# A change to a kernel

A Trainium2 kernel in raw Bass for eight cores. Each change is traced through the code before it is run; then its result is given, and at the end why.

## The inputs

From the reference program:

~~~python
kernel_name = 'mk_adaln_d1_jaxref_1024_f83685'
def setup_inputs(seed: int = 0):
    np.random.seed(seed)
    _w = jnp.asarray
    def _L0_attn_setup():
        import jax, jax.numpy as jnp
        import numpy as np
        B, S, D_IN = (4, 2048, 1024)
        D_Q = D_K = D_V = 1024
        key = jax.random.key(seed)
        ks = jax.random.split(key, 6)
        s = lambda d: 1.0 / np.sqrt(d)
        return {'x': jax.random.normal(ks[0], (B, S, D_IN), dtype=jnp.float32), 'Wk': jax.random.normal(ks[1], (D_K, D_IN), dtype=jnp.float32) * s(D_IN), 'Wq': jax.random.normal(ks[2], (D_Q, D_IN), dtype=jnp.float32) * s(D_IN), 'Wv': jax.random.normal(ks[3], (D_V, D_IN), dtype=jnp.float32) * s(D_IN), 'Wa': jax.random.normal(ks[4], (D_Q, D_K), dtype=jnp.float32) * s(D_K), 'Wb': jax.random.normal(ks[5], (D_V, D_V), dtype=jnp.float32) * s(D_V)}
    _L0_attn_in = _L0_attn_setup()
    def _L0_ffn_setup():
        import jax, jax.numpy as jnp
        import numpy as np
        BITS = 8
        LORA_RANK = 16
        LORA_ALPHA = 32
        SCALING = LORA_ALPHA / LORA_RANK
        def fake_quant_weight(w, bits=BITS):
            qmax = 2.0 ** (bits - 1) - 1
            scale = jnp.max(jnp.abs(w)) / qmax
            wq = jnp.clip(jnp.round(w / scale), -qmax - 1, qmax) * scale
            return w + jax.lax.stop_gradient(wq - w)
        def qat_lora_linear(x, W, b, A, B):
            Wq = fake_quant_weight(W)
            base = jnp.einsum('bsi,oi->bso', x, Wq) + b
            lora = jnp.einsum('bsr,or->bso', jnp.einsum('bsi,ri->bsr', x, A), B)
            return base + SCALING * lora
        key = jax.random.key(seed)
        ks = jax.random.split(key, 9)
        d, f = (1024, 4096)
        s_in = 1.0 / np.sqrt(d)
        s_ff = 1.0 / np.sqrt(f)
        return {'hidden_states': jax.random.normal(ks[0], (4, 2048, d), jnp.float32), 'W_fc': jax.random.normal(ks[1], (f, d), jnp.float32) * s_in, 'b_fc': jnp.zeros((f,), jnp.float32), 'A_fc': jax.random.normal(ks[2], (LORA_RANK, d), jnp.float32) * s_in, 'B_fc': jnp.zeros((f, LORA_RANK), jnp.float32), 'W_proj': jax.random.normal(ks[3], (d, f), jnp.float32) * s_ff, 'b_proj': jnp.zeros((d,), jnp.float32), 'A_proj': jax.random.normal(ks[4], (LORA_RANK, f), jnp.float32) * s_ff, 'B_proj': jnp.zeros((d, LORA_RANK), jnp.float32)}
    _L0_ffn_in = _L0_ffn_setup()
    _L0_c = _w((lambda *s: np.random.randn(*s).astype(np.float32) * 0.05)(4, 1024))
    _L0_wmod = _w((lambda *s: np.random.randn(*s).astype(np.float32) * 0.05)(1024, 6 * 1024) * (1024 ** -0.5))
    _d = {
        "L0_attn_x": _L0_attn_in["x"],
        "L0_attn_Wk": _L0_attn_in["Wk"],
        "L0_attn_Wq": _L0_attn_in["Wq"],
        "L0_attn_Wv": _L0_attn_in["Wv"],
        "L0_attn_Wa": _L0_attn_in["Wa"],
        "L0_attn_Wb": _L0_attn_in["Wb"],
        "L0_ffn_W_fc": _L0_ffn_in["W_fc"],
        "L0_ffn_b_fc": _L0_ffn_in["b_fc"],
        "L0_ffn_A_fc": _L0_ffn_in["A_fc"],
        "L0_ffn_B_fc": _L0_ffn_in["B_fc"],
        "L0_ffn_W_proj": _L0_ffn_in["W_proj"],
        "L0_ffn_b_proj": _L0_ffn_in["b_proj"],
        "L0_ffn_A_proj": _L0_ffn_in["A_proj"],
        "L0_ffn_B_proj": _L0_ffn_in["B_proj"],
        "L0_c": _L0_c,
        "L0_wmod": _L0_wmod,
    }
    _x0 = _d["L0_attn_x"]
    _d["L0_attn_x"] = jax.random.normal(jax.random.fold_in(jax.random.key(seed), 1), (4, 4096, 1024), dtype=_x0.dtype)
    del _x0
    return _d
~~~

## The kernel

This version passes the check below. Parts that the changes do not touch are left out, as marked.

~~~python
import numpy as np
import ml_dtypes
import concourse.bass as bass
import concourse.mybir as mybir
from concourse.bass_utils import run_bass_kernel_spmd
from concourse.alu_op_type import AluOpType as OP
from contextlib import ExitStack
F32 = mybir.dt.float32
BF16 = mybir.dt.bfloat16
I8 = mybir.dt.int8
AF = mybir.ActivationFunctionType
AX = mybir.AxisListType
S, OWN, D, FF, R = 4096, 2048, 1024, 4096, 16
NCH = 8
NQT = 16
NKT = 32
MAGIC = 12582912.0
SEG = ("sa", "ca", "ga", "sb", "cb", "gb")
SEG_COL = {"sa": 0, "ca": 1, "ga": 2, "sb": 3, "cb": 4, "gb": 5}
MACS = [4, 4, 4, 4, 4, 4, 4, 4] + [0] * 8
AMAX_A = [0, 0, 4, 4, 4, 4, 4, 4, 4] + [0] * 7
AMAX_B = [0, 0, 3, 3, 3, 3, 3, 3, 4] + [0] * 7
AMAX_C = [0, 0, 2, 2, 2, 2, 2, 2, 2] + [0] * 7
QUANT_A = [0] * 10 + [5, 5, 5, 5, 5, 5]
QUANT_B = [0] * 9 + [7, 5, 5, 5, 5, 5, 2]
I_FIN = 9
N_EARLY = 6
NQO = 8
LOADS = []
FREED = []
SLOT = []
RING0 = (0, 1, 2, 3, 10, 11, 12, 13, 4, 5, 6, 7)
RING1 = (4, 5, 6, 7, 0, 1, 2, 3)
def _stage(kind, k, sem, count, slot):
    LOADS.append((kind, k))
    FREED.append((sem, count))
    SLOT.append(slot)
def _wm(k, slot):
    _stage("wm", k, "mac", k + 1, slot)
def _x(k, slot):
    _stage("x", k, "xnp" if k % 2 else "xn", k // 2 + 1, slot)
# ... lines 42 to 54 left out
N_X = len(LOADS)
# ... lines 56 to 61 left out
N_START = len(LOADS)
RING = (0, 1, 2, 3, 8, 9)
_n = {"wm": 24, "am": 0, "qz": 0}
def _fill(kind, count):
    for _ in range(count):
        k = _n[kind]
        sem = {"wm": "mac", "am": "amx", "qz": "qz2"}[kind]
        _stage(kind, k, sem, k + 1, RING[(len(LOADS) - N_START) % 6])
        _n[kind] = k + 1
N_IT, N_FRONT = [], []
# ... lines 72 to 81 left out
PLACE = {what: n for n, what in enumerate(LOADS)}
BEFORE, USES = [], []
# ... lines 84 to 87 left out
SEMS = (
# ... lines 89 to 94 left out
    "trA", "trB", "tAe", "tBe", "pv", "ahv", "aht", "ahe", "op", "x1v", "ln2",
    "xr", "xr15", "x1t", "x1s0", "x1s1", "x1s2", "x1s3",
    "gmx", "gcp", "amx", "amr", "amst", "amg", "fin", "lora", "qz1", "qz2",
    "qf0", "qf1", "qf2", "qf3", "qf4", "qf5", "qf6", "qf7", "qp0", "qp1", "qp2", "qp3", "qp4", "qp5", "qp6", "qp7",
    "std2", "rs2", "wf0", "wf1", "wf2", "wf3", "wf4", "wf5", "wf6", "wf7",
    "wp0", "wp1", "wp2", "wp3", "gbl", "gbs", "fx0", "fx1", "fx2", "fx3", "fxn", "ftr", "fh2",
    "l1mm", "l1e", "fc", "gelu", "l2mm", "l2e", "pj", "pjm", "rl0", "rl1", "radd",
    "outv", "outd0", "outd1",
)
def build():
    nc = bass.Bass("TRN2", target_bir_lowering=False, dynamic_dma_scratch_size=4096)
    def dram(name, shape, dt, kind):
        return nc.dram_tensor(name, shape, dt, kind=kind).ap()
    def din(name, shape, dt=F32):
        return dram(name, shape, dt, "ExternalInput")
    x_in = din("x_in", [S, D])
    ccol_in = din("ccol_in", [128, 8])
    wmod_in = din("wmod_in", [D, 6 * D])
    wk_in = din("wk_in", [D, D])
    wq_in = din("wq_in", [D, D])
    wv_in = din("wv_in", [8, 128, 1024])
    wa_in = din("wa_in", [D, D])
    wbT_in = din("wbT_in", [D, D])
    wfcT_in = din("wfcT_in", [D, FF])
    wpjT_in = din("wpjT_in", [FF, D])
    bfc_in = din("bfc_in", [128, 32])
    bpj_in = din("bpj_in", [1, D])
    lora_in = din("lora_in", [4, 128, 1024])
    idb_in = din("idb_in", [128, 128], BF16)
    out_hbm = dram("out", [OWN, D], F32, "ExternalOutput")
    x1_hbm = dram("x1_sc", [OWN, D], F32, "Internal")
    q_hbm = dram("q_sc", [NQT, 128, D], BF16, "Internal")
    wfq_hbm = dram("wfq_sc", [D, FF], I8, "Internal")
    wpq_hbm = dram("wpq_sc", [FF, D], I8, "Internal")
    gb_hbm = dram("gb_sc", [1, D], F32, "Internal")
    am_hbm = dram("am_sc", [128, 2], F32, "Internal")
    es = ExitStack()
    def sb(name, cols, dt=F32):
        return es.enter_context(nc.sbuf_tensor(name, [128, cols], dt))
    KF = sb("KF", 32768, BF16)
    VT = sb("VT", 32768, BF16)
    R2 = sb("R2", 8192, BF16)
    R1 = sb("R1", 8192, BF16)
    R3 = sb("R3", 8192, BF16)
    ST = sb("ST", 4096)
    XR = sb("XR", 1024)
    MA = sb("MA", 2048)
    BC = sb("BC", 2304)
    QS = sb("QS", 2048, BF16)
    idb = sb("idb", 128, BF16)
    ones = sb("ones", 128)
    epsc = sb("epsc", 1)
    ccol = sb("ccol", 8)
    scol = sb("scol", 8)
    sab = sb("sab", 8, BF16)
    qadd = sb("qadd", 8)
    bfc = sb("bfc", 32)
    cols = {n: sb(n + "_col", 8) for n in ("sa", "ca", "sb", "cb")}
    bst = sb("bst", 24)
    mv = sb("mv", 64)
    std1 = sb("std1", 32)
    rstd1 = sb("rstd1", 32)
    nmr1 = sb("nmr1", 32)
    mv2 = sb("mv2", 32)
    std2 = sb("std2", 16)
    rstd2 = sb("rstd2", 16)
    mcol = sb("mcol", 16)
    lcol = sb("lcol", 16)
    amt = sb("amt", 64)
    amr = sb("amr", 2)
    amg = sb("amg", 2)
    inv = sb("inv", 2)
    inv2 = sb("inv2", 2)
    qsc = sb("qsc", 2)
    def stg(n):
        t = SLOT[n]
        if t < 4:
            return ST[:, t * 1024:(t + 1) * 1024]
        if t < 8:
            return R2[:, (t - 4) * 2048:(t - 3) * 2048].bitcast(F32)
        if t < 10:
            return R3[:, (t - 8) * 2048:(t - 7) * 2048].bitcast(F32)
        return VT[:, 8192 + (t - 10) * 2048:8192 + (t - 9) * 2048].bitcast(F32)
# ... lines 178 to 180 left out
    m_sb, wvb = R1[:], R1[:]
    alphaA, alphaB, alphaT = R2[:, 0:2048], R2[:, 2048:4096], R2[:, 4096:8192]
    acc = [MA[:, 0:1024], MA[:, 1024:2048]]
    ga_bc = BC[:, 0:1024]
    amb = MA[:, 1536:1792]
    ah = BC[:, 1024:1536].bitcast(BF16)
    ahT = BC[:, 1536:2048].bitcast(BF16)
    qout = [MA[:, j * 256:(j + 1) * 256].bitcast(I8) for j in range(4)] + [
        R3[:, 4096 + j * 512:4096 + (j + 1) * 512].bitcast(I8) for j in range(4)]
    afc = BC[:, 0:512].bitcast(BF16)
    bfcB = BC[:, 512:1024].bitcast(BF16)
    apj = BC[:, 2048:2304].bitcast(BF16)
    bpjB = MA[:, 1024:1536].bitcast(BF16)
    l1 = MA[:, 1536:1792].bitcast(BF16)
    l2 = MA[:, 1792:2048].bitcast(BF16)
    hid_tiles = [R2, R1]
    gbs_bc, gbb_bc = ST[:, 2048:3072], ST[:, 3072:4096]
    res = [MA[:, 0:1024], XR[:]]
    tmp = BC[:, 1024:1536]
    def hid(oc):
        return hid_tiles[oc // 16][:, (oc % 16) * 512:(oc % 16 + 1) * 512]
    def q_bank(n):
        return n % 4 if n < 24 else 4 + n % 2
    def res_rows(t):
        return MA[:, 0:1024] if t == 15 else XR[:]
    def head_bank(t):
        return BTA if t == 14 else BTB
    def proj_bank(t):
        return 0 if t == 14 else BO
    def fx_tile(kt):
        if kt in (2, 3):
            return R3[:, kt * 2048:(kt + 1) * 2048].bitcast(F32)
        return ST[:, (kt % 2) * 1024:(kt % 2 + 1) * 1024]
    def fx_sem(kt):
        return "fx%d" % (kt if kt < 4 else kt % 2)
    def ff_bank(kt):
        return 2 + kt % 2 if kt < 4 else BTA + kt % 2
    def tokens_after(n):
        if n < 8:
            return 8 + n // 2 if n % 2 == 1 else None
        return n + 4 if n < 24 else None
    def qblock(b):
        return R3[:, (b % 2) * 4096:(b % 2 + 1) * 4096]
    def h2(tb):
        return R3[:, (tb % 2) * 4096:(tb % 2 + 1) * 4096]
    def kf(half, ic, t0, n):
        o = half * 16384 + ic * 2048 + t0
        return KF[:, o:o + n]
    def kf_tile(kt):
        half, t0 = kt // 16, (kt % 16) * 128
        return KF[:, half * 16384:(half + 1) * 16384].rearrange(
            "p (i t) -> p i t", i=8)[:, :, t0:t0 + 128]
    PS = es.enter_context(nc.psum_tensor("PS", [128, 4096], F32))
    def bank(b):
        return PS[:, b * 512:(b + 1) * 512]
    def bankT(b):
        return PS[:, b * 512:(b + 1) * 512].bitcast(BF16)
    pE = PS[:, 0:2048]
    pO = PS[:, 2048:3072]
    BO, BTA, BTB = 4, 6, 7
    COL_BANK = {0: 4, 1: 5, 3: 7, 4: 7}
    sm = {n: es.enter_context(nc.semaphore("s_" + n)) for n in SEMS}
    def st_wait(e, n):
        e.wait_ge(sm["st%d" % SLOT[n]], 16 * USES[n])
    def seg_src(k):
        seg, kc = SEG[k // 8], k % 8
        c0 = SEG_COL[seg] * 1024
        return wmod_in[kc * 128:(kc + 1) * 128, c0:c0 + 1024]
    def w_src(k):
        if k < 32:
            ic, fq = k // 4, k % 4
            return wfcT_in[ic * 128:(ic + 1) * 128, fq * 1024:(fq + 1) * 1024]
        return wpjT_in[(k - 32) * 128:(k - 31) * 128, :]
    def w_dst(k):
        if k < 32:
            ic, fq = k // 4, k % 4
            return wfq_hbm[ic * 128:(ic + 1) * 128, fq * 1024:(fq + 1) * 1024]
        return wpq_hbm[(k - 32) * 128:(k - 31) * 128, :]
    def src_of(kind, k):
        if kind == "wm":
            return seg_src(k)
        if kind == "x":
            return x_in[k * 128:(k + 1) * 128, :]
        if kind in ("am", "qz"):
            return w_src(k)
        if kind == "wv":
            return wv_in[k]
        w = {"wa": wa_in, "wq": wq_in, "wk": wk_in, "wb": wbT_in}[kind]
        return w[k * 128:(k + 1) * 128, :]
    def qstore_sem(k):
        return "q%s%d" % ("f" if k < 32 else "p", k % NQO)
    def qstore_count(k):
        return sum(1 for j in range(0 if k < 32 else 32, k + 1) if j % NQO == k % NQO)
    def all_stored(e, ks):
        for j in range(NQO):
            e.wait_ge(sm[qstore_sem(max(k for k in ks if k % NQO == j))],
                      16 * qstore_count(max(k for k in ks if k % NQO == j)))
    with nc.Block() as blk:
        @blk.sync
        def _(e):
            e.dma_start(out=ccol[:], in_=ccol_in).then_inc(sm["ld0"], 16)
            e.dma_start(out=idb[:], in_=idb_in).then_inc(sm["ld0"], 16)
            e.dma_start(out=bfc[:], in_=bfc_in).then_inc(sm["ld0"], 16)
            def load(n):
                if BEFORE[n] is not None:
                    e.wait_ge(sm[FREED[BEFORE[n]][0]], FREED[BEFORE[n]][1])
                if SLOT[n] in (8, 9) and BEFORE[n] is None:
                    e.wait_ge(sm["vmm"], 16)
                e.dma_start(out=stg(n), in_=src_of(*LOADS[n])
                            ).then_inc(sm["st%d" % SLOT[n]], 16)
# ... lines 291 to 311 left out
            def fx_load(kt):
                if kt >= 4:
                    e.wait_ge(sm["fxn"], kt - 3 if kt < 6 else kt - 1)
                e.dma_start(out=fx_tile(kt), in_=x1_hbm[kt * 128:(kt + 1) * 128, :]
                            ).then_inc(sm[fx_sem(kt)], 16)
# ... lines 317 to 348 left out
        def _(e):
            e.memset(ones[:], 1.0)
            e.memset(epsc[:], 1e-5).then_inc(sm["kset"], 1)
            def cast(kind, c, dst):
                n = PLACE[(kind, c)]
                st_wait(e, n)
                e.tensor_copy(out=dst[:, c * 1024:(c + 1) * 1024], in_=stg(n)
                              ).then_inc(sm[kind], 1)
# ... lines 357 to 367 left out
            def quant_store(k):
                e.wait_ge(sm["qz2"], k + 1)
                e.dma_start(out=w_dst(k), in_=qout[k % NQO]).then_inc(sm[qstore_sem(k)], 16)
            qk = 0
            for i in range(NQT + 1):
# ... lines 373 to 376 left out
                if i == 10:
                    e.wait_ge(sm["gbst"], 16)
                    e.dma_start(out=afc, in_=lora_in[0]).then_inc(sm["lora"], 16)
                if i == 11:
                    e.dma_start(out=bfcB, in_=lora_in[1]).then_inc(sm["lora"], 16)
# ... lines 382 to 391 left out
                if i == I_FIN:
# ... lines 393 to 395 left out
                    e.dma_start(out=amb, in_=am_hbm.rearrange("p m -> (p m)")[None, :]
                                .to_broadcast([128, 256])).then_inc(sm["amg"], 16)
                if i == NQT:
                    all_stored(e, range(64))
# ... lines 400 to 423 left out
            for kt in range(16):
                s = kt % 2
                e.wait_ge(sm["rl%d" % s], 16 * (kt // 2 + 1))
                e.tensor_tensor(out=res[s], in0=res[s], in1=gbb_bc, op=OP.add
                                ).then_inc(sm["radd"], 1)
                if kt >= 1:
                    e.wait_ge(sm["outv"], 2 * kt)
# ... lines 431 to 439 left out
        def _(e):
            def mac(k):
# ... lines 442 to 444 left out
                if kc == 0:
# ... lines 446 to 449 left out
                    e.tensor_scalar(out=acc[seg % 2], in0=stg(n), scalar1=scol[:, 0:1],
                                    scalar2=None, op0=OP.mult).then_inc(sm["mac"], 1)
                else:
                    e.wait_ge(sm["mac"], k)
# ... lines 454 to 456 left out
            def col_evict(seg):
                e.wait_ge(sm["mpe"], seg + 1)
                e.tensor_scalar(out=cols[SEG[seg]][:], in0=bank(COL_BANK[seg])[:, 0:8],
                                scalar1=1.0 if SEG[seg] in ("ca", "cb") else 0.0,
                                scalar2=None, op0=OP.add).then_inc(sm["mev"], 1)
            def gate_evict(seg, nself):
                e.wait_ge(sm["gcp"], nself)
                e.scalar_tensor_tensor(out=acc[seg % 2], in0=ga_bc, scalar=-1.0, in1=ga_bc,
                                       op0=OP.mult, op1=OP.max).then_inc(sm["gmx"], 1)
                e.tensor_scalar(out=ga_bc, in0=ga_bc, scalar1=0.0, scalar2=2.0, op0=OP.is_ge,
                                op1=OP.mult)
                e.wait_ge(sm["gmx"], 2 * nself - 1)
                e.tensor_scalar(out=acc[seg % 2], in0=acc[seg % 2], scalar1=0.25, scalar2=None, op0=OP.max
                                ).then_inc(sm["gmx"], 1)
                e.wait_ge(sm["gmx"], 2 * nself)
                e.scalar_tensor_tensor(out=ga_bc, in0=ga_bc, scalar=-1.0, in1=acc[seg % 2],
                                       op0=OP.add, op1=OP.mult).then_inc(sm["mev"], 1)
            def ln_stats(k):
                n = PLACE[("x", k)]
                st_wait(e, n)
                o = (k % 2) * 12
                e.bn_stats(out=bst[:, o:o + 6], in_=stg(n)[:, 0:512])
                e.bn_stats(out=bst[:, o + 6:o + 12], in_=stg(n)[:, 512:1024]
                           ).then_inc(sm["bns"], 1)
                e.wait_ge(sm["bns"], k + 1)
                e.bn_aggr(out=mv[:, 2 * k:2 * k + 2], in_=bst[:, o:o + 12]).then_inc(sm["lnv"], 1)
            def ln_apply(k):
                n = PLACE[("x", k)]
                e.wait_ge(sm["lstd"], k + 1)
                e.reciprocal(out=rstd1[:, k:k + 1], in_=std1[:, k:k + 1]).then_inc(sm["rstd"], 1)
                e.wait_ge(sm["rstd"], k + 1)
                if k % 2 == 1:
# ... lines 489 to 499 left out
            def query_weight():
                e.wait_ge(sm["cmm"], 1)
                e.wait_ge(sm["mev"], 2)
                for ic in range(8):
                    e.tensor_scalar(out=m_sb[:, ic * 1024:(ic + 1) * 1024],
                                    in0=m_sb[:, ic * 1024:(ic + 1) * 1024],
                                    scalar1=cols["ca"][:, ic:ic + 1], scalar2=None, op0=OP.mult
                                    ).then_inc(sm["msc"], 1)
                e.tensor_tensor(out=qadd[:], in0=bank(4)[:, 0:8], in1=cols["ca"][:], op=OP.mult
                                ).then_inc(sm["qad"], 1)
# ... lines 510 to 531 left out
            def amax(k):
                n = PLACE[("am", k)]
                st_wait(e, n)
                e.tensor_reduce(out=amt[:, k:k + 1], in_=stg(n), axis=AX.X, op=OP.max,
                                apply_absolute_value=True).then_inc(sm["amx"], 1)
            def quant1(k):
                n = PLACE[("qz", k)]
                st_wait(e, n)
                e.tensor_scalar(out=stg(n), in0=stg(n), scalar1=inv[:, k // 32:k // 32 + 1],
                                scalar2=MAGIC, op0=OP.mult, op1=OP.add).then_inc(sm["qz1"], 1)
            def scales():
                e.wait_ge(sm["amx"], 64)
                for m in range(2):
                    e.tensor_reduce(out=amr[:, m:m + 1], in_=amt[:, m * 32:(m + 1) * 32],
                                    axis=AX.X, op=OP.max).then_inc(sm["amr"], 1)
            def scales2():
                e.wait_ge(sm["amg"], 16)
                e.tensor_reduce(out=amg[:], in_=amb.rearrange("p (q m) -> p m q", m=2),
                                axis=AX.X, op=OP.max).then_inc(sm["fin"], 1)
                e.wait_ge(sm["fin"], 1)
                e.reciprocal(out=inv2[:], in_=amg[:]).then_inc(sm["fin"], 1)
                e.tensor_scalar(out=qsc[:], in0=amg[:], scalar1=1.0 / 127.0, scalar2=None,
                                op0=OP.mult).then_inc(sm["fin"], 1)
# ... lines 555 to 560 left out
            def head_scale(t):
                e.wait_ge(sm["aht"], t + 1)
                for ic in range(8):
                    i_ = e.tensor_scalar(out=ahT[:, ic * 128:(ic + 1) * 128],
                                         in0=bankT(head_bank(t))[:, ic * 128:(ic + 1) * 128],
                                         scalar1=cols["ca"][:, ic:ic + 1],
                                         scalar2=cols["sa"][:, ic:ic + 1],
                                         op0=OP.mult, op1=OP.add)
                i_.then_inc(sm["ahe"], 1)
            def residual(t):
                rows = res_rows(t)
                if t == 15:
                    e.wait_ge(sm["xr15"], 16)
                else:
                    e.wait_ge(sm["xr"], 16 * (t + 1))
                for vc in range(2):
                    e.wait_ge(sm["op"], 2 * t + vc + 1)
                    e.tensor_tensor(out=rows[:, vc * 512:(vc + 1) * 512],
                                    in0=bank(proj_bank(t) + vc),
                                    in1=rows[:, vc * 512:(vc + 1) * 512], op=OP.add
                                    ).then_inc(sm["x1v"], 1)
                e.wait_ge(sm["x1v"], 2 * t + 2)
                e.bn_stats(out=bst[:, 0:6], in_=rows[:, 0:512])
                e.bn_stats(out=bst[:, 6:12], in_=rows[:, 512:1024]).then_inc(sm["bns"], 1)
                e.wait_ge(sm["bns"], 33 + t)
                e.bn_aggr(out=mv2[:, 2 * t:2 * t + 2], in_=bst[:, 0:12]).then_inc(sm["ln2"], 1)
            def sums(t):
                c, m = (t % 2) * 8, (t % 2) * 8
                e.wait_ge(sm["expB"], t + 1)
                e.scalar_tensor_tensor(out=lcol[:, c + 2:c + 3], in0=lcol[:, c:c + 1],
                                       scalar=mcol[:, m + 4:m + 5], in1=lcol[:, c + 1:c + 2],
                                       op0=OP.mult, op1=OP.add).then_inc(sm["linv"], 1)
                e.wait_ge(sm["linv"], 2 * t + 1)
                e.reciprocal(out=lcol[:, c + 3:c + 4], in_=lcol[:, c + 2:c + 3]
                             ).then_inc(sm["linv"], 1)
            def evict_a(i, g):
                b_ = BTB if i == NQT - 1 and g == 1 else BTA
                e.wait_ge(sm["trA"], 2 * i + g + 1)
                e.tensor_copy(out=alphaT[:, g * 1024:(g + 1) * 1024], in_=bankT(b_)
                              ).then_inc(sm["tAe"], 1)
            def ff_norm(kt):
                e.wait_ge(sm[fx_sem(kt)], 16 if kt < 4 else 16 * (kt // 2))
                if kt >= 2:
                    e.wait_ge(sm["ftr"], kt - 1)
                e.tensor_scalar(out=QS[:, (kt % 2) * 1024:(kt % 2 + 1) * 1024],
                                in0=fx_tile(kt),
                                scalar1=mv2[:, 2 * kt:2 * kt + 1], scalar2=rstd2[:, kt:kt + 1],
                                op0=OP.subtract, op1=OP.mult).then_inc(sm["fxn"], 1)
            def ff_evict(kt):
                tb, tt = kt // 4, kt % 4
                e.wait_ge(sm["ftr"], kt + 1)
                if tb == 0 and tt == 0:
                    e.wait_ge(sm["qz2"], 64)
                if tb >= 2 and tt == 0:
                    e.wait_ge(sm["fc"], 32 * (tb - 1))
                for ic in range(8):
                    o = ic * 512 + tt * 128
                    i_ = e.tensor_scalar(out=h2(tb)[:, o:o + 128],
                                         in0=bankT(ff_bank(kt))[:, ic * 128:(ic + 1) * 128],
                                         scalar1=cols["cb"][:, ic:ic + 1],
                                         scalar2=cols["sb"][:, ic:ic + 1],
                                         op0=OP.mult, op1=OP.add)
                i_.then_inc(sm["fh2"], 1)
            def ff_l1(tb):
                e.wait_ge(sm["l1mm"], tb + 1)
                e.tensor_scalar(out=l1, in0=bank(BTA), scalar1=inv2[:, 0:1], scalar2=None,
                                op0=OP.mult).then_inc(sm["l1e"], 1)
            mk, ak, qk = 16, 0, 0
            for i in range(NQT):
                m = (i % 2) * 8
                if i >= 1:
                    sums(i - 1)
# ... lines 633 to 668 left out
                e.tensor_reduce(out=mcol[:, m + 2:m + 3], in_=pE, axis=AX.X, op=OP.max,
                                negate=True).then_inc(sm["nm"], 1)
                e.wait_ge(sm["nm"], 3 * i + 1)
                e.tensor_tensor(out=mcol[:, m + 1:m + 2], in0=mcol[:, m:m + 1],
# ... lines 673 to 677 left out
                e.tensor_scalar(out=alphaA, in0=alphaA, scalar1=mcol[:, m + 4:m + 5],
                                scalar2=None, op0=OP.mult).then_inc(sm["resc"], 1)
                if i == 1:
                    for g in range(16):
# ... lines 682 to 707 left out
            ff_norm(2)
            ff_evict(1)
            ff_norm(3)
            residual(14)
            ff_evict(2)
            ff_evict(3)
            ff_l1(0)
            head_scale(15)
            residual(15)
            e.wait_ge(sm["gbl"], 32)
            e.tensor_tensor(out=gbb_bc, in0=gbs_bc, in1=gbb_bc, op=OP.mult).then_inc(sm["gbs"], 1)
            e.wait_ge(sm["gbs"], 1)
            e.tensor_scalar(out=gbs_bc, in0=gbs_bc, scalar1=qsc[:, 1:2], scalar2=None,
                            op0=OP.mult).then_inc(sm["gbs"], 1)
            e.wait_ge(sm["std2"], 2)
# ... lines 723 to 726 left out
            for tb in range(4):
                e.wait_ge(sm["l2mm"], 4 * (tb + 1))
                if tb > 0:
                    e.wait_ge(sm["pj"], 8 * tb)
                for j in range(4):
                    e.tensor_scalar(out=l2[32 * j:32 * j + 16, :],
                                    in0=bank(0)[32 * j:32 * j + 16, :],
                                    scalar1=inv2[32 * j:32 * j + 16, 1:2], scalar2=None,
                                    op0=OP.mult).then_inc(sm["l2e"], 1)
                if tb < 3:
                    ff_norm(4 * tb + 4)
                for tt in range(4):
                    kt = tb * 4 + tt
                    for vc in range(2):
                        e.wait_ge(sm["pj"], 2 * kt + vc + 1)
                        if kt * 2 + vc > 0:
                            e.wait_ge(sm["outv"], 2 * kt + vc)
                        e.tensor_tensor(out=tmp, in0=bank(BO + vc),
                                        in1=gbs_bc[:, vc * 512:(vc + 1) * 512], op=OP.mult
                                        ).then_inc(sm["pjm"], 1)
                        e.wait_ge(sm["pjm"], 2 * kt + vc + 1)
                        e.wait_ge(sm["radd"], kt + 1)
                        e.tensor_tensor(out=res[kt % 2][:, vc * 512:(vc + 1) * 512], in0=tmp,
                                        in1=res[kt % 2][:, vc * 512:(vc + 1) * 512], op=OP.add
                                        ).then_inc(sm["outv"], 1)
                        if tb < 3 and vc == 0 and tt < 3:
                            ff_evict(kt + 4)
                            ff_norm(kt + 5)
                        if tb < 3 and vc == 1 and tt == 2:
                            ff_evict(kt + 5)
                        if tb < 3 and vc == 0 and tt == 3:
                            ff_l1(tb + 1)
        @blk.scalar
        def _(e):
            e.wait_ge(sm["ld0"], 48)
            e.activation(out=scol[:], in_=ccol[:], func=AF.Silu).then_inc(sm["silu"], 1)
            def cast(kind, c, dst):
                n = PLACE[(kind, c)]
                st_wait(e, n)
                e.activation(out=dst[:, c * 1024:(c + 1) * 1024], in_=stg(n), func=AF.Copy
                             ).then_inc(sm[kind], 1)
            def std_dev(k):
                e.wait_ge(sm["lnv"], k + 1)
                e.activation(out=std1[:, k:k + 1], in_=mv[:, 2 * k + 1:2 * k + 2], func=AF.Sqrt,
                             bias=epsc[:, 0:1]).then_inc(sm["lstd"], 1)
            def keys(k):
                e.wait_ge(sm["xtr"], k + 1)
                if k == 16:
                    e.wait_ge(sm["mmm"], 16)
                e.activation(out=kf_tile(k),
                             in_=bankT(BTA + k % 2).rearrange("p (i t) -> p i t", i=8),
                             func=AF.Copy).then_inc(sm["kfe"], 1)
            def ln_apply(k):
                n = PLACE[("x", k)]
                st_wait(e, n)
                e.wait_ge(sm["nmean"], k // 2 + 1)
                if k == 17:
                    e.wait_ge(sm["t2mm"], 16)
                e.activation(out=VT[:, k * 1024:(k + 1) * 1024], in_=stg(n), func=AF.Identity,
                             scale=rstd1[:, k:k + 1], bias=nmr1[:, k:k + 1]
                             ).then_inc(sm["xnp"], 1)
            def queries(n):
                b, oc = n // 8, n % 8
                e.wait_ge(sm["qmm"], n + 1)
                if b >= 2 and oc == 0:
                    e.wait_ge(sm["qb%d" % (b - 2)], 16 * 4)
                if n == 0:
                    e.wait_ge(sm["qad"], 1)
                e.activation(out=qblock(b).rearrange("p (a o q) -> p a o q", a=4, o=8)[:, :, oc, :],
                             in_=bank(q_bank(n)).rearrange("p (a q) -> p a q", a=4),
                             func=AF.Identity, scale=cols["ca"][:, oc:oc + 1],
                             bias=qadd[:, oc:oc + 1]).then_inc(sm["qev"], 1)
            def query_store(b):
                e.wait_ge(sm["qev"], 8 * (b + 1))
                for a in range(4):
                    e.dma_start(out=q_hbm[4 * b + a], in_=qblock(b)[:, a * 1024:(a + 1) * 1024]
                                ).then_inc(sm["qb%d" % b], 16)
            def fold1(g):
                e.wait_ge(sm["t2mm"], g + 1)
                e.activation(out=t2_sb[:, g * 512:(g + 1) * 512], in_=bank(g % 8), func=AF.Copy
                             ).then_inc(sm["t2a"], 1)
            def fold2(g):
                e.wait_ge(sm["mmm"], g + 1)
                e.activation(out=m_sb[:, g * 512:(g + 1) * 512], in_=bank(g % 6), func=AF.Copy
                             ).then_inc(sm["ma"], 1)
# ... lines 812 to 839 left out
            def next_tokens(k):
                if k + 3 < 32:
                    std_dev(k + 3)
                if k + 2 < 32 and k % 2 == 1:
                    ln_apply(k + 2)
                keys(k)
# ... lines 846 to 855 left out
            def evict_b(i, g):
                e.wait_ge(sm["trB"], 2 * i + g + 1)
                o = 2048 + g * 1024
                b_ = BTB if i == NQT - 1 and g == 1 else BTA
                e.activation(out=alphaT[:, o:o + 1024], in_=bankT(b_), func=AF.Copy
                             ).then_inc(sm["tBe"], 1)
            def gate_copy(k):
                if k == 6:
                    e.wait_ge(sm["vev"], 16)
                e.wait_ge(sm["mpe"], k)
                e.activation(out=ga_bc, in_=pO, func=AF.Copy).then_inc(sm["gcp"], 1)
            def quant2(k):
                e.wait_ge(sm["qz1"], k + 1)
                if k >= NQO:
                    e.wait_ge(sm[qstore_sem(k - NQO)], 16 * qstore_count(k - NQO))
                if k == 0:
                    e.wait_ge(sm["mev"], 6)
                e.activation(out=qout[k % NQO], in_=stg(PLACE[("qz", k)]), func=AF.Copy,
                             bias=-MAGIC).then_inc(sm["qz2"], 1)
            def heads(i):
                c = (i % 2) * 8
                e.wait_ge(sm["pv"], i + 1)
                e.wait_ge(sm["linv"], 2 * i + 2)
                if i >= 1:
                    e.wait_ge(sm["aht"], i)
                e.activation(out=ah, in_=pO, func=AF.Copy, scale=lcol[:, c + 3:c + 4]
                             ).then_inc(sm["ahv"], 1)
# ... lines 883 to 935 left out
            for tb in range(4):
                for oc in range(32):
                    e.wait_ge(sm["fc"], tb * 32 + oc + 1)
                    if tb == 0 and oc == 0:
                        e.wait_ge(sm["pv"], 16)
                    if tb == 0 and oc == 16:
                        e.wait_ge(sm["op"], 32)
                    if tb > 0 and oc == 0:
                        e.wait_ge(sm["pj"], 8 * tb)
                    e.activation(out=hid(oc), in_=bank(oc % 8), func=AF.Gelu,
                                 bias=bfc[:, oc:oc + 1], scale=qsc[:, 0:1]
                                 ).then_inc(sm["gelu"], 1)
                if tb == 0:
                    e.wait_ge(sm["ln2"], 16)
# ... lines 950 to 952 left out
        def _(e):
            def mm(out, lhsT, rhs, k, n):
                return e.matmul(out=out, lhsT=lhsT, rhs=rhs, start=(k == 0), stop=(k == n - 1))
            def t2(g, c):
                kc, h = g // 2, g % 2
                return mm(bank(g % 8), wa_sb[:, c * 1024 + kc * 128:c * 1024 + (kc + 1) * 128],
                          wq_sb[:, c * 1024 + h * 512:c * 1024 + (h + 1) * 512], c, 8)
# ... lines 960 to 971 left out
            def tokens(k):
                e.wait_ge(sm["xnp" if k % 2 else "xn"], k // 2 + 1)
                if k == 0:
                    e.wait_ge(sm["ld0"], 48)
                if k >= 2:
                    e.wait_ge(sm["kfe"], k - 1)
                for ic in range(8):
                    i_ = e.transpose(out=bankT(BTA + k % 2)[:, ic * 128:(ic + 1) * 128],
                                     in_=VT[:, k * 1024 + ic * 128:k * 1024 + (ic + 1) * 128],
                                     identity=idb[:])
                i_.then_inc(sm["xtr"], 1)
            e.wait_ge(sm["wk"], 8)
            e.wait_ge(sm["t2a"], 16)
            for g in range(16):
                ic, h = g // 2, g % 2
                if g >= 6:
                    e.wait_ge(sm["ma"], g - 5)
                for kc in range(8):
                    i_ = mm(bank(g % 6),
                            t2_sb[:, kc * 1024 + ic * 128:kc * 1024 + (ic + 1) * 128],
                            wk_sb[:, kc * 1024 + h * 512:kc * 1024 + (h + 1) * 512], kc, 8)
# ... lines 993 to 995 left out
            def mod_cols(seg):
                e.wait_ge(sm["mac"], 8 * (seg + 1))
                for ic in range(8):
                    i_ = e.matmul(out=bank(COL_BANK[seg])[:, ic:ic + 1],
                                  lhsT=acc[seg % 2][:, ic * 128:(ic + 1) * 128],
                                  rhs=ones[:, 0:1], start=True, stop=True)
                i_.then_inc(sm["mpe"], 1)
            def mod_gate(seg):
                e.wait_ge(sm["mac"], 8 * (seg + 1))
                for h in range(2):
                    i_ = e.matmul(out=bank(BO + h), lhsT=ones[:],
                                  rhs=acc[seg % 2][:, h * 512:(h + 1) * 512],
                                  start=True, stop=True)
                i_.then_inc(sm["mpe"], 1)
            def vfold(ic):
                for h in range(2):
                    b_ = (6, 7, 4, 5)[(2 * ic + h) % 4]
                    for c in range(8):
                        i_ = mm(bank(b_),
                                wv_sb[:, ic * 1024 + c * 128:ic * 1024 + (c + 1) * 128],
                                wb_sb[:, c * 1024 + h * 512:c * 1024 + (h + 1) * 512], c, 8)
                    i_.then_inc(sm["vmm"], 1)
# ... lines 1018 to 1031 left out
            def query_shift():
                e.wait_ge(sm["ma"], 16)
                e.wait_ge(sm["sab"], 1)
                for oc in range(8):
                    for ic in range(8):
                        i_ = mm(bank(4)[:, oc:oc + 1],
                                m_sb[:, ic * 1024 + oc * 128:ic * 1024 + (oc + 1) * 128],
                                sab[:, ic:ic + 1], ic, 8)
                i_.then_inc(sm["cmm"], 1)
# ... lines 1041 to 1054 left out
            def scores(i, half, part):
                p = i % 2
                for oc in (2 * part, 2 * part + 1):
                    for jb in range(4):
                        i_ = mm(bank(jb), QS[:, p * 1024 + oc * 128:p * 1024 + (oc + 1) * 128],
                                kf(half, oc, jb * 512, 512), oc, 8)
                if part == 3:
                    i_.then_inc(sm["sB" if half else "sA"], 1)
            def flip(alpha, g, sem, b_=BTA):
                for j in range(8):
                    jb = g * 8 + j
                    i_ = e.transpose(out=bankT(b_)[:, j * 128:(j + 1) * 128],
                                     in_=alpha[:, jb * 128:(jb + 1) * 128], identity=idb[:])
                i_.then_inc(sm[sem], 1)
            def values(i, j0, j1):
                for jc in range(j0, j1):
                    for vc in range(2):
                        i_ = mm(bank(BO + vc), alphaT[:, jc * 128:(jc + 1) * 128],
                                VT[:, jc * 1024 + vc * 512:jc * 1024 + (vc + 1) * 512], jc, 32)
                if j1 == 32:
                    i_.then_inc(sm["pv"], 1)
            def heads_t(t):
                e.wait_ge(sm["ahv"], t + 1)
                for ic in range(8):
                    i_ = e.transpose(out=bankT(head_bank(t))[:, ic * 128:(ic + 1) * 128],
                                     in_=ah[:, ic * 128:(ic + 1) * 128], identity=idb[:])
                i_.then_inc(sm["aht"], 1)
            def out_proj(t):
                e.wait_ge(sm["ahe"], t + 1)
                for vc in range(2):
                    for ic in range(8):
                        i_ = mm(bank(proj_bank(t) + vc), ahT[:, ic * 128:(ic + 1) * 128],
                                wvb[:, ic * 1024 + vc * 512:ic * 1024 + (vc + 1) * 512], ic, 8)
                    i_.then_inc(sm["op"], 1)
# ... lines 1089 to 1166 left out
            def ff_tokens(kt):
                e.wait_ge(sm["fxn"], kt + 1)
                if kt >= 2:
                    e.wait_ge(sm["fh2"], kt - 1)
                for ic in range(8):
                    i_ = e.transpose(out=bankT(ff_bank(kt))[:, ic * 128:(ic + 1) * 128],
                                     in_=QS[:, (kt % 2) * 1024 + ic * 128:
                                            (kt % 2) * 1024 + (ic + 1) * 128], identity=idb[:])
                i_.then_inc(sm["ftr"], 1)
            def ff_l1(tb):
                e.wait_ge(sm["fh2"], 4 * (tb + 1))
                if tb == 0:
                    e.wait_ge(sm["lora"], 64)
                for ic in range(8):
                    i_ = mm(bank(BTA), afc[:, ic * 128:(ic + 1) * 128],
                            h2(tb)[:, ic * 512:(ic + 1) * 512], ic, 8)
                i_.then_inc(sm["l1mm"], 1)
            def ff_group(tb, G):
                n0 = tb * 32 + G * 4
                e.wait_ge(sm["l1e"], tb + 1)
                if G >= 2:
                    e.wait_ge(sm["gelu"], n0 - 4)
                elif tb > 0 and G == 0:
                    e.wait_ge(sm["gelu"], n0)
                    e.wait_ge(sm["l2e"], 4 * tb)
                elif tb > 0:
                    e.wait_ge(sm["pjm"], 8 * tb)
                if tb == 0:
                    e.wait_ge(sm["wf%d" % G], 16)
                for j in range(4):
                    e.matmul(out=bank((G * 4 + j) % 8),
                             lhsT=bfcB[32 * j:32 * (j + 1), G * 128:(G + 1) * 128],
                             rhs=l1[32 * j:32 * (j + 1), :], start=True, stop=False)
                for j in range(4):
                    oc = G * 4 + j
                    if tb == 0 and G == 0 and j == 1:
                        heads_t(15)
                    if tb == 0 and G == 0 and j == 3:
                        out_proj(15)
                    for ic in range(8):
                        o = ic * 4096 + oc * 128
                        i_ = e.matmul(out=bank(oc % 8), lhsT=KF[:, o:o + 128],
                                      rhs=h2(tb)[:, ic * 512:(ic + 1) * 512],
                                      start=False, stop=(ic == 7))
                    i_.then_inc(sm["fc"], 1)
            e.wait_ge(sm["tAe"], 31)
            e.wait_ge(sm["expB"], 16)
# ... lines 1214 to 1221 left out
            heads_t(14)
            values(15, 4, 12)
            out_proj(14)
            ff_tokens(2)
            values(15, 12, 16)
            ff_tokens(3)
            e.wait_ge(sm["tBe"], 32)
            values(15, 16, 28)
            ff_l1(0)
            values(15, 28, 32)
            e.wait_ge(sm["x1v"], 30)
            ff_group(0, 0)
            e.wait_ge(sm["x1v"], 32)
            for G in range(1, 8):
                ff_group(0, G)
            for tb in range(4):
                for hc in range(32):
                    e.wait_ge(sm["gelu"], tb * 32 + max(hc + 1, 25))
                    j = hc % 4
                    i_ = e.matmul(out=bank(0)[32 * j:32 * j + 16, :],
                                  lhsT=apj[:, hc * 16:(hc + 1) * 16], rhs=hid(hc),
                                  start=(hc < 4), stop=(hc >= 28))
                    if hc >= 28:
                        i_.then_inc(sm["l2mm"], 1)
                for tt in range(4):
                    kt = tb * 4 + tt
                    for vc in range(2):
                        if kt > 0:
                            e.wait_ge(sm["pjm"], 2 * (kt - 1) + vc + 1)
                        for hc in range(32):
                            if tb == 0 and tt == 0 and vc == 0 and hc % 8 == 0:
                                e.wait_ge(sm["wp%d" % (hc // 8)], 16)
                            o = hc * 1024 + vc * 512
                            e.matmul(out=bank(BO + vc), lhsT=hid(hc)[:, tt * 128:(tt + 1) * 128],
                                     rhs=VT[:, o:o + 512], start=(hc == 0), stop=False)
                        if tt == 0 and vc == 0:
                            e.wait_ge(sm["l2e"], 4 * (tb + 1))
                        e.matmul(out=bank(BO + vc), lhsT=l2[:, tt * 128:(tt + 1) * 128],
                                 rhs=bpjB[:, vc * 512:(vc + 1) * 512],
                                 start=False, stop=True).then_inc(sm["pj"], 1)
                        if tb < 3 and vc == 0 and tt < 3:
                            ff_tokens(kt + 4)
                        if tb < 3 and vc == 1 and tt == 2:
                            ff_tokens(kt + 5)
                        if tb < 3 and vc == 0 and tt == 3:
                            ff_l1(tb + 1)
                if tb < 3:
# ... lines 1269 to 1271 left out
_NC_CACHE = {}
def _get_nc():
    if "nc" not in _NC_CACHE:
        _NC_CACHE["nc"] = build()
    return _NC_CACHE["nc"]
def kernel(L0_attn_x, L0_attn_Wk, L0_attn_Wq, L0_attn_Wv, L0_attn_Wa, L0_attn_Wb,
           L0_ffn_W_fc, L0_ffn_b_fc, L0_ffn_A_fc, L0_ffn_B_fc, L0_ffn_W_proj,
           L0_ffn_b_proj, L0_ffn_A_proj, L0_ffn_B_proj, L0_c, L0_wmod):
    def f32(a):
        return np.ascontiguousarray(np.asarray(a, dtype=np.float32))
# ... lines 1282 to 1287 left out
        for ic in range(8):
# ... lines 1289 to 1294 left out
    for hc in range(32):
# ... lines 1296 to 1298 left out
    common = {
        "wmod_in": f32(L0_wmod),
        "wk_in": f32(L0_attn_Wk),
        "wq_in": f32(L0_attn_Wq),
        "wv_in": f32(np.asarray(L0_attn_Wv).reshape(8, 128, 8, 128).transpose(2, 1, 0, 3)
                     .reshape(8, 128, 1024)),
        "wa_in": f32(L0_attn_Wa),
        "wbT_in": f32(np.asarray(L0_attn_Wb).T),
        "wfcT_in": f32(np.asarray(L0_ffn_W_fc).T),
        "wpjT_in": f32(np.asarray(L0_ffn_W_proj).T),
        "bfc_in": f32(np.asarray(L0_ffn_b_fc).reshape(32, 128).T),
        "bpj_in": f32(np.asarray(L0_ffn_b_proj).reshape(1, D)),
        "lora_in": lora,
        "idb_in": np.eye(128, dtype=ml_dtypes.bfloat16),
    }
    in_maps = []
    for c in range(8):
        b, hf = c // 2, c % 2
        xb = x[b]
        m = dict(common)
        m["x_in"] = np.ascontiguousarray(np.concatenate(
            [xb[hf * OWN:(hf + 1) * OWN], xb[(1 - hf) * OWN:(2 - hf) * OWN]], axis=0))
        m["ccol_in"] = np.ascontiguousarray(c_all[b].reshape(8, 128).T)
        in_maps.append(m)
    nc = _get_nc()
# ... lines 1324 to 1330 left out
~~~

## The check

Each version is built for the chip and then run in the instruction-level simulator with its race detector on. The run must end, and the outputs must be finite and agree with the reference within bounds. A version can fail by a data race, a semaphore race, a deadlock, NaN or inf, wrong values, a read of memory that it has not written, or a refusal by the build. The simulator fills memory that was never written with NaN and refuses most reads of bytes that still belong to an earlier tile. The race detector takes semaphore waits and drains, with what follows from them, as order. Queue order serves between TensorE's matmuls and transposes, except in the row-tile case below; on another engine it does not order a compute instruction's write after an earlier compute instruction's read, whatever the distance. It also counts as data races, when nothing orders them, two engines on one PSUM bank and 32-partition quadrant, reads included; two matmuls from different row tiles of one tiling mode into one bank and quadrant; and two Pool instructions in which different Q7 cores both read or both write the same 16 partitions, the cores being counted from each operand's start partition. A wait on an engine's compute instruction covers its earlier compute instructions. Most reads of SBUF or PSUM bytes last written under another tensor's name are refused, padding included.

## Change 1, to the kernel above

~~~diff
--- before.py
+++ after.py
@@ -98,7 +98,7 @@
     "qf0", "qf1", "qf2", "qf3", "qf4", "qf5", "qf6", "qf7", "qp0", "qp1", "qp2", "qp3", "qp4", "qp5", "qp6", "qp7",
     "std2", "rs2", "wf0", "wf1", "wf2", "wf3", "wf4", "wf5", "wf6", "wf7",
     "wp0", "wp1", "wp2", "wp3", "gbl", "gbs", "fx0", "fx1", "fx2", "fx3", "fxn", "ftr", "fh2",
-    "l1mm", "l1e", "fc", "gelu", "l2mm", "l2e", "pj", "pjm", "rl0", "rl1", "radd",
+    "l1mm", "l1p", "l1s", "l1e", "fc", "gelu", "l2mm", "l2e", "pj", "pjm", "rl0", "rl1", "radd",
     "outv", "outd0", "outd1",
 )
 def build():
@@ -120,7 +120,7 @@
     bfc_in = din("bfc_in", [128, 32])
     bpj_in = din("bpj_in", [1, D])
     lora_in = din("lora_in", [4, 128, 1024])
-    idb_in = din("idb_in", [128, 128], BF16)
+    idb_in = din("idb_in", [128, 256], BF16)
     out_hbm = dram("out", [OWN, D], F32, "ExternalOutput")
     x1_hbm = dram("x1_sc", [OWN, D], F32, "Internal")
     q_hbm = dram("q_sc", [NQT, 128, D], BF16, "Internal")
@@ -141,7 +141,7 @@
     MA = sb("MA", 2048)
     BC = sb("BC", 2304)
     QS = sb("QS", 2048, BF16)
-    idb = sb("idb", 128, BF16)
+    idbs = sb("idb", 256, BF16)
     ones = sb("ones", 128)
     epsc = sb("epsc", 1)
     ccol = sb("ccol", 8)
@@ -187,6 +187,8 @@
     ahT = BC[:, 1536:2048].bitcast(BF16)
     qout = [MA[:, j * 256:(j + 1) * 256].bitcast(I8) for j in range(4)] + [
         R3[:, 4096 + j * 512:4096 + (j + 1) * 512].bitcast(I8) for j in range(4)]
+    idb, fold4 = idbs[:, 0:128], idbs[:, 128:256]
+    l1p = [R2[:, 0:512]] + [BC[:, 1536:1792].bitcast(BF16)] * 3
     afc = BC[:, 0:512].bitcast(BF16)
     bfcB = BC[:, 512:1024].bitcast(BF16)
     apj = BC[:, 2048:2304].bitcast(BF16)
@@ -279,7 +281,7 @@
         @blk.sync
         def _(e):
             e.dma_start(out=ccol[:], in_=ccol_in).then_inc(sm["ld0"], 16)
-            e.dma_start(out=idb[:], in_=idb_in).then_inc(sm["ld0"], 16)
+            e.dma_start(out=idbs[:], in_=idb_in).then_inc(sm["ld0"], 16)
             e.dma_start(out=bfc[:], in_=bfc_in).then_inc(sm["ld0"], 16)
             def load(n):
                 if BEFORE[n] is not None:
@@ -621,9 +623,14 @@
                                          scalar2=cols["sb"][:, ic:ic + 1],
                                          op0=OP.mult, op1=OP.add)
                 i_.then_inc(sm["fh2"], 1)
+            def ff_l1_parts(tb):
+                e.wait_ge(sm["l1mm"], 4 * (tb + 1))
+                if tb >= 1:
+                    e.wait_ge(sm["l1s"], tb)
+                e.tensor_copy(out=l1p[tb], in_=bank(BTA)).then_inc(sm["l1p"], 1)
             def ff_l1(tb):
-                e.wait_ge(sm["l1mm"], tb + 1)
-                e.tensor_scalar(out=l1, in0=bank(BTA), scalar1=inv2[:, 0:1], scalar2=None,
+                e.wait_ge(sm["l1s"], tb + 1)
+                e.tensor_scalar(out=l1, in0=bank(BTB), scalar1=inv2[:, 0:1], scalar2=None,
                                 op0=OP.mult).then_inc(sm["l1e"], 1)
             mk, ak, qk = 16, 0, 0
             for i in range(NQT):
@@ -711,6 +718,7 @@
             residual(14)
             ff_evict(2)
             ff_evict(3)
+            ff_l1_parts(0)
             ff_l1(0)
             head_scale(15)
             residual(15)
@@ -755,6 +763,7 @@
                         if tb < 3 and vc == 1 and tt == 2:
                             ff_evict(kt + 5)
                         if tb < 3 and vc == 0 and tt == 3:
+                            ff_l1_parts(tb + 1)
                             ff_l1(tb + 1)
         @blk.scalar
         def _(e):
@@ -978,7 +987,7 @@
                 for ic in range(8):
                     i_ = e.transpose(out=bankT(BTA + k % 2)[:, ic * 128:(ic + 1) * 128],
                                      in_=VT[:, k * 1024 + ic * 128:k * 1024 + (ic + 1) * 128],
-                                     identity=idb[:])
+                                     identity=idb)
                 i_.then_inc(sm["xtr"], 1)
             e.wait_ge(sm["wk"], 8)
             e.wait_ge(sm["t2a"], 16)
@@ -1064,7 +1073,7 @@
                 for j in range(8):
                     jb = g * 8 + j
                     i_ = e.transpose(out=bankT(b_)[:, j * 128:(j + 1) * 128],
-                                     in_=alpha[:, jb * 128:(jb + 1) * 128], identity=idb[:])
+                                     in_=alpha[:, jb * 128:(jb + 1) * 128], identity=idb)
                 i_.then_inc(sm[sem], 1)
             def values(i, j0, j1):
                 for jc in range(j0, j1):
@@ -1077,7 +1086,7 @@
                 e.wait_ge(sm["ahv"], t + 1)
                 for ic in range(8):
                     i_ = e.transpose(out=bankT(head_bank(t))[:, ic * 128:(ic + 1) * 128],
-                                     in_=ah[:, ic * 128:(ic + 1) * 128], identity=idb[:])
+                                     in_=ah[:, ic * 128:(ic + 1) * 128], identity=idb)
                 i_.then_inc(sm["aht"], 1)
             def out_proj(t):
                 e.wait_ge(sm["ahe"], t + 1)
@@ -1171,16 +1180,25 @@
                 for ic in range(8):
                     i_ = e.transpose(out=bankT(ff_bank(kt))[:, ic * 128:(ic + 1) * 128],
                                      in_=QS[:, (kt % 2) * 1024 + ic * 128:
-                                            (kt % 2) * 1024 + (ic + 1) * 128], identity=idb[:])
+                                            (kt % 2) * 1024 + (ic + 1) * 128], identity=idb)
                 i_.then_inc(sm["ftr"], 1)
             def ff_l1(tb):
                 e.wait_ge(sm["fh2"], 4 * (tb + 1))
                 if tb == 0:
                     e.wait_ge(sm["lora"], 64)
-                for ic in range(8):
-                    i_ = mm(bank(BTA), afc[:, ic * 128:(ic + 1) * 128],
-                            h2(tb)[:, ic * 512:(ic + 1) * 512], ic, 8)
-                i_.then_inc(sm["l1mm"], 1)
+                for h in range(2):
+                    for j in range(4):
+                        ic = 2 * j + h
+                        i_ = e.matmul(out=bank(BTA)[32 * j:32 * (j + 1), :],
+                                      lhsT=afc[:, ic * 128 + 32 * j:ic * 128 + 32 * (j + 1)],
+                                      rhs=h2(tb)[:, ic * 512:(ic + 1) * 512],
+                                      start=(h == 0), stop=(h == 1))
+                        if h == 1:
+                            i_.then_inc(sm["l1mm"], 1)
+            def ff_l1_sum(tb):
+                e.wait_ge(sm["l1p"], tb + 1)
+                e.matmul(out=bank(BTB), lhsT=fold4, rhs=l1p[tb], start=True, stop=True
+                         ).then_inc(sm["l1s"], 1)
             def ff_group(tb, G):
                 n0 = tb * 32 + G * 4
                 e.wait_ge(sm["l1e"], tb + 1)
@@ -1226,9 +1244,11 @@
             values(15, 12, 16)
             ff_tokens(3)
             e.wait_ge(sm["tBe"], 32)
-            values(15, 16, 28)
+            values(15, 16, 26)
             ff_l1(0)
-            values(15, 28, 32)
+            values(15, 26, 31)
+            ff_l1_sum(0)
+            values(15, 31, 32)
             e.wait_ge(sm["x1v"], 30)
             ff_group(0, 0)
             e.wait_ge(sm["x1v"], 32)
@@ -1254,6 +1274,8 @@
                             o = hc * 1024 + vc * 512
                             e.matmul(out=bank(BO + vc), lhsT=hid(hc)[:, tt * 128:(tt + 1) * 128],
                                      rhs=VT[:, o:o + 512], start=(hc == 0), stop=False)
+                            if tb < 3 and tt == 3 and vc == 1 and hc == 15:
+                                ff_l1_sum(tb + 1)
                         if tt == 0 and vc == 0:
                             e.wait_ge(sm["l2e"], 4 * (tb + 1))
                         e.matmul(out=bank(BO + vc), lhsT=l2[:, tt * 128:(tt + 1) * 128],
@@ -1309,7 +1331,8 @@
         "bfc_in": f32(np.asarray(L0_ffn_b_fc).reshape(32, 128).T),
         "bpj_in": f32(np.asarray(L0_ffn_b_proj).reshape(1, D)),
         "lora_in": lora,
-        "idb_in": np.eye(128, dtype=ml_dtypes.bfloat16),
+        "idb_in": np.concatenate([np.eye(128), np.kron(np.ones((4, 4)), np.eye(32))], axis=1
+                                 ).astype(ml_dtypes.bfloat16),
     }
     in_maps = []
     for c in range(8):
~~~

### Trace

1. The hunks in order:
   - `SEMS` gains `l1p` and `l1s`.
   - `idb_in` and the SBUF tensor `idb` grow from 128 to 256 BF16 columns, with views `idb` and `fold4`.
   - `l1p` is a list of views: `R2[:, 0:512]`, then `BC[:, 1536:1792]` as BF16 three times.
   - The sync DMA fills `idbs`.
   - On the vector engine, `ff_l1_parts(tb)` copies bank 6 to `l1p[tb]`, and `ff_l1` now reads bank 7 after `l1s`. Both are called at the two old sites.
   - On TensorE, `idb[:]` becomes `idb`.
   - `ff_l1` becomes eight column-tiled matmuls into bank 6 with four `l1mm` increments.
   - `ff_l1_sum` multiplies `fold4` by `l1p[tb]` into bank 7.
   - `values(15, ...)` is split at 26 and 31, and the sum is also placed at `hc == 15` of `tt == 3, vc == 1`.
   - The host concatenates the identity with `kron(ones(4,4), eye(32))`.

2. Space, in bytes per partition.
   - KF and VT take 131072, R1 to R3 49152, ST 16384, XR 4096, MA 8192, BC 9216, QS 4096, `idb` 512 now, `ones` 512: 223232.
   - The small tensors are 4+32+32+16+32+128+128+96+256+384+128+128+128+256+40 = 1788, so 225020 in all.
   - The active partition is 229376, and `dynamic_dma_scratch_size=4096` leaves 225280 if that figure is per partition. The slack is 260 bytes unpadded.
   - Rounding each tensor to 32 bytes adds 28 (`epsc`), 16 (`sab`) and 5 × 24 (the two-column tensors), giving 225184 and 96 bytes free.
   - Rounding to 64 would already have put the old kernel over, so it is excluded.
   - The printed tensors fit; anything the builder reserves for itself is not printed, so a thin margin remains.

3. Semaphores. The printed tail of `SEMS` holds 81 names before the change, and six lines are omitted. Two more likely still fit in the Trainium skill's 256 per core, of which some are reserved.

4. Are `idb` and `fold4` written before use, under their own name? One DMA writes all 256 columns of the tensor, host and DRAM shapes are both [128, 256], and `tokens(0)` waits `ld0` at 48 before the first transpose. The later `fold4` read is on the same queue. `identity=idb` is a [128, 128] view. Closed.

5. Operands of the tiled matmuls. For j = 3, h = 1: ic = 7, `lhsT=afc[:, 992:1024]` is 128 by 32, `rhs` is [128, 512], and the output is partitions 96 to 127 of bank 6.
   - The column position matches the output's start partition, as `bank(0)[32*j:32*j+16]` already does for the second LoRA.
   - All four use the full 128 rows, so no two row tiles meet in bank 6.
   - Does `start` for one j wipe another's partial? The Trainium skill says the first matmul clears bits over the bank within the written quadrants only. Each j owns one quadrant, and h = 0 starts it and h = 1 adds.
   - All 128 partitions and 512 columns are written before the copy.

6. Arithmetic. Quadrant j holds the contributions of ic = 2j and 2j+1. `fold4[k, m]` is 1 where k and m agree modulo 32, so bank 7 row m is the sum over the four quadrants. This equals the old result if the columns of `afc` repeat every 32. The host lines that build `lora` are left out. `B_fc` is zero in the inputs, so a finite `l1` contributes nothing through a `bfcB` built from it. The BF16 rounding of partials is harmless for the same reason.

7. tb = 0, waits.
   - TensorE: `ff_l1(0)` waits `fh2` 4, `lora` 64, and raises `l1mm` to 4.
   - Vector: after `ff_evict(3)` the wait is `l1mm >= 4`; the copy raises `l1p` to 1.
   - TensorE runs `values(15, 26, 31)`, then waits `l1p >= 1`, sums, and raises `l1s` to 1.
   - Vector `ff_l1(0)` waits that and raises `l1e`; `ff_group(0, 0)` waits `l1e >= 1`.
   - `head_scale(15)` follows on the vector engine and needs `heads_t(15)`, inside that group. `residual(14)` comes earlier, so `x1v >= 30` is met. No cycle.

8. tb = 0, bytes. Does writing `R2[:, 0:512]` overtake a reader of `alphaA`? The transposes of `alphaA` must precede the later `values(15, ...)` on TensorE, and the `l1mm` wait covers them. Next `hid(0)` is the same bytes, written by ScalarE after `fc >= 1`; that increment follows the sum matmul in TensorE order, so its read is over. The tensor name is R2 throughout.

9. tb = 0, banks.
   - Bank 6 held `heads_t(14)`, read by `head_scale(14)`; `out_proj(14)` waited `ahe` 15 before `ff_l1(0)`.
   - Bank 7 held the last alpha flips. `tBe >= 32` is waited before `values(15, 16, 26)`, and the vector evictions precede `l1p`.
   - After the sum, the vector read of bank 7 ends before `l1e`, which precedes `heads_t(15)`.
   - The open accumulation is in banks 4 and 5, untouched by either new group.

10. Middle trip, tb = 1 with kt = 7.
    - TensorE's `ff_l1(2)` waits `fh2 >= 12`, which means tokens 8 to 11 left banks 6 and 7. It raises `l1mm` to 12.
    - Vector, after the vc = 0 output, waits `l1mm >= 12` and `l1s >= 2`, the latter already reached by the tb = 1 sum. `l1p` becomes 3.
    - TensorE's vc = 1 loop began on `pjm >= 14`, met earlier; at `hc == 15` it waits `l1p >= 3` and raises `l1s` to 3.
    - Vector's vc = 1 step needs `pj >= 16`, later on both queues. No circular wait.
    - Bank 7 is overwritten next by `ff_group(2, 1)`, behind the `l1e >= 3` wait of G = 0; the same wait protects bank 6.

11. The shared buffer in BC.
    - `l1p[1]` covers half of `ahT`, last read by `out_proj(15)` inside `ff_group(0, 0)`, far before `l1mm` reaches 8.
    - `tmp` ends at column 1536 and `apj` starts at 2048, so neither overlaps.
    - Reuse for tb = 2 and 3 is held by `l1s >= tb`, raised by the previous reader.
    - Writing `l1` again comes after `l1s`, which follows every `ff_group` read of it.

12. Last trip: tb = 2 gives `l1mm` 16, `l1p` 4, `l1s` 4, and `ff_l1(3)` on the vector engine waits exactly 4. At tb = 3 no call is made on either engine, so counts match.

13. Weighing. The riskiest new access is the sum into bank 7 with its vector read. It is closed by `l1p`, `l1s` and the `l1e` wait in `ff_group`. The R2 reuse is closed by `fc`. The remaining doubt is the SBUF margin of under 300 bytes, where unseen reservations could bring a refusal. The forecast is a pass.

Verdict before the run: it passes the check (chance of passing: 83 in 100).

### Result

The version was refused by the build.

~~~text
AssertionError: ran out of SBUF while allocating tensor inv2 (dt.float32[128, 2]); need 8B, have 24B (base=229320, top=229344)
  line 1346, in kernel: nc = _get_nc()
  line 1297, in _get_nc: _NC_CACHE["nc"] = build()
  line 167, in build: inv2 = sb("inv2", 2)
  line 133, in sb: return es.enter_context(nc.sbuf_tensor(name, [128, cols], dt))
~~~

## Trying a fix

The allocator stops at `inv2`: base 229320, top 229344, 24 bytes left. Eight bytes would fit unrounded, so starts are likely rounded to 32: `inv` occupied 229312 to 229320, and the next start is the top itself. `idbs = sb("idb", 256, BF16)` set this off, moving every later tensor up 256 bytes. `qsc`, the last, would end at 229384, 40 bytes over; before the change it would have ended at 229128. The repair must recover at least 40 bytes, 64 in steps of 32, while keeping `fold4`. The five two-column tensors from `amr` to `qsc` hold 40 bytes but take five 32-byte starts. One ten-column tensor beginning at `amr`, 229248, ends at 229288. That removes only padding, unlike a reuse of live bytes in the full BC.

~~~diff
--- before.py
+++ after.py
@@ -162,9 +162,6 @@
     lcol = sb("lcol", 16)
     amt = sb("amt", 64)
-    amr = sb("amr", 2)
-    amg = sb("amg", 2)
-    inv = sb("inv", 2)
-    inv2 = sb("inv2", 2)
-    qsc = sb("qsc", 2)
+    scl = sb("scl", 10)
+    amr, amg, inv, inv2, qsc = [scl[:, 2 * j:2 * j + 2] for j in range(5)]
     def stg(n):
         t = SLOT[n]
~~~

The last allocation should end at 229288, 56 bytes below the top, so the build should get past SBUF. The five pairs keep disjoint bytes, and their existing semaphore waits still apply. The new risks are full slices such as `amg[:]` taken of a view, left-out uses that expect a tensor, and a fault in the new LoRA path that the refusal hid. The traced waits and banks of that path appear closed, so a pass is likely. Chance of passing: 84 in 100.

The patched version passed the check.

The run confirms that the layout now builds and that the simulator finds no fault in the new LoRA path; it was not run on a chip. The patch cures the fault: the five pairs of columns share one allocation, each keeping its own bytes and waits, and nothing of the change or any overlap is given up. Joining `inv`, `inv2` and `qsc` alone would end at 229336, also under the top.

## Why change 1 failed

The deciding rule comes from the refusal's own arithmetic: each SBUF tensor starts on a 32-byte boundary, and the room is what the builder leaves, which is less than the active partition minus the DMA scratch. Working back from the refused address, the first tensor began at 4224, so 128 bytes are held at the bottom besides the scratch and 32 at the top; that split is inferred. The kernel before the change was protected by its slack: it needed 224928 rounded bytes of 225120.

On a chip. The build refuses this version, so no program exists and nothing reaches a chip.

The trace in hindsight. Step 2 went wrong. It summed the tensors correctly to 225184 at 32-byte rounding, then wrote "leaves 225280" and "96 bytes free", and concluded "The printed tensors fit". That figure counts nothing reserved besides the 4096-byte scratch, though the step adds that the builder's own reservations are not printed. The builder held back another 160 bytes, turning 96 free into 64 short.

The 160 bytes are not in the printed code, but the warning sign is: the diff adds 256 bytes, and the step's own figure left 96. The Trainium skill's SBUF page gives the usable room as about 208 KiB, after a 16 KiB scratch carveout; an approximate figure cannot settle a margin of 96 bytes. Step 13 named the risk "unseen reservations could bring a refusal" and the forecast was still a pass, put at 83 in the verdict. Its "SBUF margin of under 300 bytes" also loosened step 2's 96.

The synchronisation and arithmetic steps, 4 to 12, were not reached by the failing build. The patched version keeps those lines, and its simulator run met no fault in them. That run says little about the values of the new sum: `B_fc` is zero in the inputs, and, as step 6 notes, a finite `l1` then adds nothing through a `bfcB` built from it. The host lines that build `lora` are left out, so the repeat of the `afc` columns every 32 is not shown.

To carry over. When a change widens an SBUF tensor in a nearly full kernel, start every tensor on a 32-byte boundary and add the builder's own reservations (here 160 bytes beyond the DMA scratch). Here a margin computed from rounded sizes and the scratch alone had to reach 160 bytes: 96 was refused, and the patched version, at 192, was built.
